# A change to a kernel

A Trainium2 kernel in raw Bass. Each change is traced through the code before it is run; then its result is given, and at the end why.

## The inputs

From the reference program:

~~~python
kernel_name = 'mk_adaln_d1_jaxref_r8_08b360'
_drawn_inputs = setup_inputs
def setup_inputs(seed: int=0):
    np.random.seed(seed)
    _w = jnp.asarray
    def _L0_attn_setup():
        import jax, jax.numpy as jnp
        import numpy as np
        B, S, HID = (2, 256, 256)
        NH, NKV, HD = (16, 4, 128)
        KV_DIM = NKV * HD
        key = jax.random.key(seed)
        ks = jax.random.split(key, 7)
        sc = 0.02
        return {'hidden_states': jax.random.normal(ks[0], (B, S, HID), dtype=jnp.float32), 'Wq': jax.random.normal(ks[1], (NH * HD, HID), dtype=jnp.float32) * sc, 'Wk': jax.random.normal(ks[2], (KV_DIM, HID), dtype=jnp.float32) * sc, 'Wv': jax.random.normal(ks[3], (KV_DIM, HID), dtype=jnp.float32) * sc, 'Wo': jax.random.normal(ks[4], (HID, NH * HD), dtype=jnp.float32) * sc, 'bo': jnp.zeros((HID,), dtype=jnp.float32)}
    _L0_attn_in = _L0_attn_setup()
    def _L0_ffn_setup():
        import jax, jax.numpy as jnp
        import numpy as np
        HIDDEN = 256
        INTER = 688
        LUT_SIZE = 16
        def _ghost_linear(x, idx, lut):
            w = lut[idx]
            return jnp.einsum('bsh,oh->bso', x, w)
        key = jax.random.key(seed)
        k_x, k_lut, k_g, k_u, k_d = jax.random.split(key, 5)
        x = jax.random.normal(k_x, (2, 512, HIDDEN), dtype=jnp.float32)
        lut = jax.random.normal(k_lut, (LUT_SIZE,), dtype=jnp.float32) * 0.02
        gate_idx = jax.random.randint(k_g, (INTER, HIDDEN), 0, LUT_SIZE, dtype=jnp.int32)
        up_idx = jax.random.randint(k_u, (INTER, HIDDEN), 0, LUT_SIZE, dtype=jnp.int32)
        down_idx = jax.random.randint(k_d, (HIDDEN, INTER), 0, LUT_SIZE, dtype=jnp.int32)
        return {'x': x, 'lut': lut, 'gate_idx': gate_idx, 'up_idx': up_idx, 'down_idx': down_idx}
    _L0_ffn_in = _L0_ffn_setup()
    _L0_c = _w((lambda *s: np.random.randn(*s).astype(np.float32) * 0.05)(4, 256))
    _L0_wmod = _w((lambda *s: np.random.randn(*s).astype(np.float32) * 0.05)(256, 6 * 256) * 256 ** (-0.5))
    _d = {'L0_attn_hidden_states': _L0_attn_in['hidden_states'], 'L0_attn_Wq': _L0_attn_in['Wq'], 'L0_attn_Wk': _L0_attn_in['Wk'], 'L0_attn_Wv': _L0_attn_in['Wv'], 'L0_attn_Wo': _L0_attn_in['Wo'], 'L0_attn_bo': _L0_attn_in['bo'], 'L0_ffn_lut': _L0_ffn_in['lut'], 'L0_ffn_gate_idx': _L0_ffn_in['gate_idx'], 'L0_ffn_up_idx': _L0_ffn_in['up_idx'], 'L0_ffn_down_idx': _L0_ffn_in['down_idx'], 'L0_c': _L0_c, 'L0_wmod': _L0_wmod}
    _x0 = _d['L0_attn_hidden_states']
    _d['L0_attn_hidden_states'] = jax.random.normal(jax.random.fold_in(jax.random.key(seed), 1), (4, 512, 256), dtype=_x0.dtype)
    del _x0
    return _d
def setup_inputs(seed=0):
    import zlib
    import numpy as np
    out = dict(_drawn_inputs(seed))
    spreads = {'L0_attn_bo': (0.0, 0.331)}
    factors = {'L0_attn_Wq': 4.878,
     'L0_attn_Wk': 4.669,
     'L0_attn_Wv': 3.856,
     'L0_attn_Wo': 3.871,
     'L0_ffn_lut': 5.442}
    for name, (base, spread) in spreads.items():
        noise = np.random.default_rng([zlib.crc32(name.encode()), seed]).standard_normal(out[name].shape)
        drawn = base * np.exp(spread * noise) if base else spread * noise
        out[name] = jnp.asarray(drawn.astype(out[name].dtype))
    for name, factor in factors.items():
        out[name] = (out[name] * factor).astype(out[name].dtype)
    return out
~~~

## The kernel

This version passes the check below. Parts that the changes do not touch are left out, as marked.

~~~python
from contextlib import ExitStack
import concourse.bass as bass
from concourse import mybir
F32 = mybir.dt.float32
F16 = mybir.dt.float16
I32 = mybir.dt.int32
ALU = mybir.AluOpType
ACT = mybir.ActivationFunctionType
AX = mybir.AxisListType
P = 128
NB, S, HID = 4, 512, 256
NG, NR, HD = 4, 4, 128
NT = S // P
NC = HID // P
NQ = NG * NR * HD
INTER = 688
FT = -(-INTER // P)
LAST_F = INTER - (FT - 1) * P
LUT = 16
STEPS = NG * NT
EPS = 1e-5
NEG = -3e38
SC = 64.0
# ... lines 24 to 27 left out
LAG_PV, LAG_O = 2, 3
PRING = 4
PTRING = 4
RING = 4
CHUNKS = [("k", 0), ("q", 0), ("v", 0), ("q", 1), ("o", 0), ("q", 2), ("o", 1), ("q", 3), ("o", 2), ("o", 3)]
CHUNKS_EARLY = 4
CHUNK_SLOTS = {1: [4], 2: [5], 4: [6], 5: [7], 7: [8], 8: [9]}
CH = NC * 512
HALF = INTER // 2
# ... lines 37 to 53 stand in the diff
    items = [("gu", w, 0, 0)]
    for n in range(1, FT):
        items += [("gu", w, n, 0), ("hh", w, n - 1, 0)]
    return items + [("hh", w, FT - 1, 0)]
def q_items(w, g):
    return [("k", w, g, 0)] + [("q", w, g, h) for h in range(NR)]
def fillers(first, last):
    f = [[] for _ in range(STEPS)]
    def put(slots, items):
        for n, it in enumerate(items):
# ... lines 64 to 79 left out
    for s in range(STEPS):
        if not first or s >= LAG_O:
            f[s].append(("o", 0 if s >= LAG_O else -1, (s - LAG_O) % STEPS, 0))
# ... lines 83 to 87 left out
def share(items, n):
    return [it for k, it in enumerate(items) if -(-(k + 1) * NR // len(items)) - 1 == n]
def back(b, s, k, first):
    if s - k >= STEPS or (first and s < k):
        return None
    return (b, s - k) if s >= k else (b - 1, s - k + STEPS)
# ... lines 94 to 96 left out
def to_multiply(b, s, n, first):
    return to_transpose(b, s, n - 2, first) if n >= 2 else to_transpose(b, s - 1, n + 2, first) if s else (
        None if first else to_transpose(b - 1, STEPS - 1, n + 2, False))
# ... lines 100 to 109 left out
def block_program(nc, x, wqT, wkT, wvT, woT, bo, lut, gate_iT, up_iT, down_iT, cT, wmod, out):
    with ExitStack() as ctx:
        def sb(name, shape, dt):
            return ctx.enter_context(nc.sbuf_tensor(name, shape, dt))
        def ps(name):
            return ctx.enter_context(nc.psum_tensor(name, [P, 512], F32))
        def sem(name):
            return ctx.enter_context(nc.semaphore(name))
        wq = sb("wq", [P, 2, NC, NQ], F16)
# ... lines 119 to 126 stand in the diff
        vS = sb("vS", [P, 2, 2, NT, 2 * HD], F16)
        pT = sb("pT", [P, PTRING, 2, NR * P], F16)
        oT = sb("oT", [P, 2, 2, NR, P], F16)
        hidT = sb("hidT", [P, 2, FT, S], F16)
        prob = sb("prob", [P, PRING, NR, S], F32)
        nmax = sb("nmax", [P, PRING, NR], F32)
        rsum = sb("rsum", [P, PRING, NR], F32)
        rinv = sb("rinv", [P, PRING, NR], F32)
        xn = [sb("xn1", [P, NT, HID], F32), sb("xn2", [P, NT, HID], F32)]
        x1 = sb("x1", [P, NT, HID], F32)
        acc = sb("acc", [P, NT, HID], F32)
        outb = sb("outb", [P, 2, HID], F32)
        hf = sb("hf", [P, 2, NC, S], F32)
        act_t = sb("act_t", [P, 2, S], F32)
        stats = sb("stats", [P, 2, NT, 6], F32)
        mv = sb("mv", [P, 2, NT, 2], F32)
        rstd = sb("rstd", [P, 2, NT], F32)
        nmr = sb("nmr", [P, 2, NT], F32)
        modT = sb("modT", [P, 4, NC, NB], F32)
        grow = sb("grow", [P, NB, 2, HID], F32)
        bo_row = sb("bo_row", [P, HID], F32)
        early = prob[:, 0:2, :, :].rearrange("p a h n -> p (a h n)")
        ident = sb("ident", [P, P], F32)
        mask = sb("mask", [P, S], F32)
# ... lines 151 to 162 stand in the diff
        flat = prob[:, 2:4, :, :].rearrange("p a h n -> p (a h n)")
        wm = flat[:, 0:NC * 6 * HID].rearrange("p (c n) -> p c n", c=NC)
        crep = flat[:, NC * 6 * HID:NC * 6 * HID + NC * NB * P].rearrange("p (c b n) -> p c b n", c=NC, b=NB)
        pt_ps = [ps("pt0"), ps("pt1")]
        ot_ps = [ps("ot0"), ps("ot1")]
        gen = [ps(f"gen{n}") for n in range(RING)]
        ident_set, mask_set, half_set, ident_0, mask_0 = (sem(n) for n in
                                                          ("ident_set", "mask_set", "half_set", "ident_0", "mask_0"))
        c_in, wm1_in, wm_in, lut_in, bo_in = (sem(n) for n in ("c_in", "wm1_in", "wm_in", "lut_in", "bo_in"))
        x_in, x1_in = sem("x_in"), sem("x1_in")
        early_in = [sem(f"early_in{n}") for n in range(CHUNKS_EARLY)]
        stage_in = [sem("stage_in0"), sem("stage_in1")]
        idx_in = [sem("idx_in0"), sem("idx_in1")]
        out_sent = [sem("out_sent0"), sem("out_sent1")]
        c_tanh, c_twice, c_silu, c_rep, mod_mm, mod_out = (sem(n) for n in
# ... lines 178 to 184 stand in the diff
        ot_hi, ot_lo, o_mm, o_add = sem("ot_hi"), sem("ot_lo"), sem("o_mm"), sem("o_add")
        q_mm, q_hi, q_lo = sem("q_mm"), sem("q_hi"), sem("q_lo")
        k_mm, k_hi, k_lo = sem("k_mm"), sem("k_hi"), sem("k_lo")
        v_mm, v_hi, v_lo = sem("v_mm"), sem("v_hi"), sem("v_lo")
        ln_stat = [sem("ln1_stat"), sem("ln2_stat")]
        ln_mv = [sem("ln1_mv"), sem("ln2_mv")]
        ln_eps = [sem("ln1_eps"), sem("ln2_eps")]
        ln_rstd = [sem("ln1_rstd"), sem("ln2_rstd")]
        ln_nmr = [sem("ln1_nmr"), sem("ln2_nmr")]
        ln_xn = [sem("ln1_xn"), sem("ln2_xn")]
        h_mm = [sem("h1_mm"), sem("h2_mm")]
        h_f = [sem("h1_f"), sem("h2_f")]
        h_hi = [sem("h1_hi"), sem("h2_hi")]
        h_lo = [sem("h1_lo"), sem("h2_lo")]
        x1_gate, x1_sum = sem("x1_gate"), sem("x1_sum")
        gu_mm, gu_tanh, gu_gate, gu_hid, hid_hi, hid_lo = (sem(n) for n in
                                                           ("gu_mm", "gu_tanh", "gu_gate", "gu_hid", "hid_hi", "hid_lo"))
        dn_mm, dn_gate, dn_out = sem("dn_mm"), sem("dn_gate"), sem("dn_out")
# ... lines 203 to 221 left out
        def _(sp):
            def load_chunk(n):
                kind, g = CHUNKS[n]
                if n >= CHUNKS_EARLY + 2:
                    sp.wait_ge(w_lo, n - 1)
                dst, there, _ = chunk_at(n)
                if kind == "o":
                    src = woT[g * NR * HD:(g + 1) * NR * HD, :].rearrange("(h d) n -> d h n", d=HD)
                    dst = dst.rearrange("p (h n) -> p h n", h=NR)
                else:
                    w = {"q": wqT, "k": wkT, "v": wvT}[kind]
                    src = w[:, g * 512:(g + 1) * 512].rearrange("(c p) n -> p c n", p=P)
                    dst = dst.rearrange("p (c n) -> p c n", c=NC)
                sp.dma_start(dst, src).then_inc(there, 16)
# ... lines 236 to 242 stand in the diff
                sp.dma_start(xn[0][:, :, :], x[b].rearrange("(t p) n -> p t n", p=P)).then_inc(x_in, 16)
            def store(b, i):
                sp.wait_ge(dn_out, NT * b + i + 1)
                sp.dma_start(out[b, i * P:(i + 1) * P, :], outb[:, i % 2, :]).then_inc(out_sent[i % 2], 16)
            sp.dma_start(cin[:, :, :], cT.rearrange("(c p) b -> p c b", p=P)).then_inc(c_in, 16)
            load_x(0)
            wv_d = wmod.rearrange("(c p) n -> p c n", p=P)
            sp.dma_start(wm[:, :, 0:2 * HID], wv_d[:, :, 0:2 * HID]).then_inc(wm1_in, 16)
            for n in range(2):
                load_chunk(n)
            sp.dma_start(wm[:, :, 2 * HID:6 * HID], wv_d[:, :, 2 * HID:6 * HID]).then_inc(wm_in, 16)
            for n in range(2, CHUNKS_EARLY + 2):
                load_chunk(n)
            sp.dma_start(bo_row[:, :], bo.rearrange("(o n) -> o n", o=1).broadcast_to([P, HID])).then_inc(bo_in, 16)
            sp.dma_start(lutb[:, :], lut.rearrange("(o n) -> o n", o=1).broadcast_to([P, LUT])).then_inc(lut_in, 16)
            def slots(b, first, last):
                if not last:
                    sp.wait_ge(h_mm[0], NC * b + NC)
                    load_x(b + 1)
                if first:
                    sp.dma_start(x1[:, :, :], x[b].rearrange("(t p) n -> p t n", p=P)).then_inc(x1_in, 16)
                    load_piece(0)
                    load_piece(1)
                    for s in range(STEPS):
# ... lines 267 to 276 stand in the diff
                    for r in range(2):
                        sp.wait_ge(out_sent[r], 16 * NT // 2 * b)
                    sp.dma_start(x1[:, :, :], x[b].rearrange("(t p) n -> p t n", p=P)).then_inc(x1_in, 16)
            def tail():
                for i in range(NT):
                    store(NB - 1, i)
                for r in range(2):
                    sp.wait_ge(out_sent[r], 16 * NB * NT // 2)
            batches(sp, slots, tail)
        @block.tensor
        def _(pe):
# ... lines 288 to 297 left out
            def split_product(dst, pairs, done):
                last = None
                for n, (w, m) in enumerate(pairs):
                    for k, (a, c) in enumerate(((0, 0), (0, 1), (1, 0))):
                        last = pe.matmul(dst, w(a), m(c), start=(n == 0 and k == 0),
                                         stop=(n == len(pairs) - 1 and k == 2))
                last.then_inc(done, 1)
            def scores(b, s, n):
                g, i = s // NT, TILE_OF[s % NT]
                head = NR * (STEPS * b + s) + n
# ... lines 308 to 313 left out
            def transposes(b, s, j):
                kt = key_tile(b, s, j)
                if j == 0:
                    pe.wait_ge(p_norm, STEPS * b + s + 1)
# ... lines 318 to 324 left out
            def values(b, s, j):
                g, i = s // NT, TILE_OF[s % NT]
                step = STEPS * b + s
# ... lines 328 to 332 left out
                for k, (a, c) in enumerate(((0, 0), (0, 1), (1, 0))):
# ... lines 334 to 336 left out
            def out_projection(b, s):
                step, g = STEPS * b + s, s // NT
                pe.wait_ge(ot_lo, step + 1)
                if isinstance(b, int) and b == 0:
                    pe.wait_ge(w_lo, CHUNKS.index(("o", g)) + 1)
                split_product(bank(o_add, step + 1)[:, 0:HID],
                              [(lambda a, n=n: oT[:, s % 2, a, n, :], lambda c, n=n: wo[:, c, g * NR + n, :])
                               for n in range(NR)], o_mm)
            def filler(kind, b, u, v):
                if kind == "o":
                    out_projection(b, u)
                elif kind == "mod":
                    dst = bank(mod_out, 2 * u + 2)
                    pe.wait_ge(wm_in if u else wm1_in, 16)
                    pe.wait_ge(c_silu, 1)
                    for m in range(2):
                        col = (3 * u + m) * HID
                        for c in range(NC):
                            for k in range(NC):
                                mm = pe.matmul(dst[:, (m * NC + c) * NB:(m * NC + c + 1) * NB],
# ... lines 357 to 359 left out
                elif kind == "row":
                    dst = bank(row_out, u + 1)
# ... lines 362 to 364 left out
                    for half, col in ((0, 2 * HID), (1, 5 * HID)):
                        for c in range(NC):
                            mm = pe.matmul(dst[:, half * HID:(half + 1) * HID], crep[:, c, u, :],
                                           wm[:, c, col:col + HID], start=(c == 0), stop=(c == NC - 1))
                    mm.then_inc(row_mm, 1)
                elif kind in ("h1", "h2"):
                    which = int(kind == "h2")
                    pe.wait_ge(ln_xn[which], NT * (b + 1))
                    dst = bank(h_f[which], NC * b + u + 1)
                    for t in range(NT):
                        mm = pe.transpose(dst[:, t * P:(t + 1) * P], xn[which][:, t, u * P:(u + 1) * P], ident[:, :])
                    mm.then_inc(h_mm[which], 1)
                elif kind in ("q", "k"):
                    pe.wait_ge(h_lo[0], NC * (b + 1))
                    if kind == "q":
                        if isinstance(b, int) and b == 0:
                            pe.wait_ge(w_lo, CHUNKS.index(("q", u)) + 1)
                        w, col, lo, count, done = wq, (u * NR + v) * HD, q_lo, NR * (NG * b + u) + v + 1, q_mm
                    else:
                        if isinstance(b, int) and b == 0:
                            pe.wait_ge(w_lo, CHUNKS.index(("k", 0)) + 1)
                        w, col, lo, count, done = wk, u * HD, k_lo, NG * b + u + 1, k_mm
                    split_product(bank(lo, count)[:, :],
                                  [(lambda a, c=c: w[:, a, c, col:col + HD], lambda m, c=c: hT[0][:, m, c, :])
                                   for c in range(NC)], done)
                elif kind == "v":
                    if isinstance(b, int) and b == 0:
                        pe.wait_ge(w_lo, CHUNKS.index(("v", 0)) + 1)
                    pe.wait_ge(h_lo[0], NC * (b + 1))
                    split_product(bank(v_lo, 2 * NT * b + NT * u + v + 1)[:, 0:2 * HD],
                                  [(lambda a, c=c: hT[0][:, a, c, v * P:(v + 1) * P],
                                    lambda m, c=c: wv[:, m, c, u * 2 * HD:(u + 1) * 2 * HD])
                                   for c in range(NC)], v_mm)
# ... lines 398 to 417 stand in the diff
            def attend(b, s, n, first):
                new, old = to_transpose(b, s, n, first), to_multiply(b, s, n, first)
                if new:
                    transposes(*new)
                if old:
                    values(*old)
            per_batch = {sc_max: NR * STEPS, v_lo: 2 * NT, o_add: STEPS, q_lo: NR * NG, k_lo: NG}
            start = []
            def slots(b, first, last):
                if not first:
# ... lines 428 to 430 left out
                    assert all(u is v for (u, _), (v, _) in zip(users, entry)) and (turn[0] - start[0]) % RING == 0
                    users[:] = [(u, n + per_batch[u] * (b - 1)) for u, n in entry]
                fill = fillers(first, last)
                for s in range(STEPS):
# ... lines 435 to 439 left out
            def tail():
                for s in range(STEPS, STEPS + LAG_O):
# ... lines 442 to 444 left out
                for kind, _, u, v in TAIL:
                    filler(kind, NB - 1, u, v)
            batches(pe, slots, tail)
        @block.scalar
        def _(act):
            def high(dst, src, ready, count, done, scale=1.0):
                act.wait_ge(ready, count)
                act.activation(dst, src, ACT.Copy, scale=scale).then_inc(done, 1)
            def split_weight(n):
                kind, g = CHUNKS[n]
# ... lines 455 to 460 stand in the diff
                src = xn[0] if which == 0 else x1
                act.activation(xn[which][:, i, :], src[:, i, :], ACT.Identity, bias=nmr[:, which, i:i + 1],
                               scale=rstd[:, which, i:i + 1]).then_inc(ln_xn[which], 1)
            def filler(kind, b, u, v, turn):
                if kind in ("h1", "h2"):
                    which = int(kind == "h2")
                    act.wait_ge(h_mm[which], NC * b + u + 1)
                    if u == 0 and isinstance(b, int) and b == 0 or which == 1:
# ... lines 469 to 471 left out
                    act.activation(hf[:, which, u, :], gen[turn][:, :], ACT.Identity,
                                   bias=modT[:, 2 * which, u, bass.ds(b, 1)],
                                   scale=modT[:, 2 * which + 1, u, bass.ds(b, 1)]).then_inc(h_f[which], 1)
                    act.wait_ge(h_f[which], NC * b + u + 1)
                    act.activation(hT[which][:, 0, u, :], hf[:, which, u, :], ACT.Copy).then_inc(h_hi[which], 1)
                elif kind == "q":
                    high(qT[:, u % 2, 0, v, :], gen[turn][:, :], q_mm, NR * (NG * b + u) + v + 1, q_hi, 1 / SC)
                elif kind == "k":
                    high(kT[:, u % 2, 0, :], gen[turn][:, :], k_mm, NG * b + u + 1, k_hi, 1 / SC)
                elif kind == "v":
                    high(vS[:, u, 0, v, :], gen[turn][:, 0:2 * HD], v_mm, 2 * NT * b + NT * u + v + 1, v_hi, 1 / SC)
                elif kind == "gu":
                    rows = P if u < FT - 1 else LAST_F
                    n = FT * b + u
                    act.wait_ge(gu_mm, 2 * n + 2)
                    if u >= 2:
                        act.wait_ge(hid_lo, n - 1)
                    act.activation(act_t[0:rows, u % 2, :], gen[turn][0:rows, :], ACT.Tanh,
                                   scale=0.5 / SC).then_inc(gu_tanh, 1)
# ... lines 491 to 496 stand in the diff
            for i in range(NT):
                normalise(0, 0, i)
            split_weight(1)
            turn = [0]
            for kind, db, u, v in PROLOGUE:
                filler(kind, db, u, v, turn[0] % RING)
                turn[0] += banks_of(kind)
            for n in range(2, CHUNKS_EARLY):
                split_weight(n)
            def high_probs(b, s, j):
# ... lines 507 to 510 left out
                high(pT[:, ring, 0, :], pt_ps[ring % 2][:, :], pt_mm, kt + 1, pt_hi, SC)
            def exponent(b, s, n):
                head = NR * (STEPS * b + s) + n
# ... lines 514 to 516 left out
                act.activation(p, p, ACT.Exp, bias=nmax[:, s % PRING, n:n + 1], scale=-1.0,
                               accum_out=rsum[:, s % PRING, n:n + 1]).then_inc(sc_exp, 1)
            def high_out(b, s):
                step = STEPS * b + s
                if not (isinstance(b, int) and step < 2):
                    act.wait_ge(o_mm, step - 1)
                high(oT[:, s % 2, 0, :, :], ot_ps[s % 2][:, :].rearrange("p (h n) -> p h n", h=NR),
                     pv_mm, key_tile(b, s, TILE_OF[s % NT]) + 1, ot_hi, 1 / SC)
            def attend(b, s, n, first):
                done, new = to_collect(b, s, n, first), to_transpose(b, s, n, first)
                if done:
                    high_out(*done)
                if new:
                    high_probs(*new)
            def slots(b, first, last):
                fill = fillers(first, last)
                for s in range(STEPS):
                    if first:
                        for n in CHUNK_SLOTS.get(s, []):
                            split_weight(n)
                    for n in range(NR):
                        attend(b, s, n, first)
                        exponent(b, s, n)
                        turn[0] += 1
                        if s == LN2_SLOT + 1 and not first:
                            normalise(1, b - 1, n)
                        if s == LN1_SLOT + 1 and not last:
                            normalise(0, b + 1, n)
# ... lines 545 to 550 stand in the diff
                        attend(NB - 1, s, n, False)
                    turn[0] += 1
                for i in range(NT):
                    normalise(1, NB - 1, i)
                for kind, _, u, v in TAIL:
                    filler(kind, NB - 1, u, v, turn[0] % RING)
                    turn[0] += banks_of(kind)
            batches(act, slots, tail)
        @block.vector
        def _(dve):
            def hold():
                dve.nop(nofuse=True)
            def low(dst, src, hi, ready, count, done, scale):
                dve.wait_ge(ready, count)
                dve.scalar_tensor_tensor(out=dst, in0=src, scalar=scale, in1=hi,
                                         op0=ALU.mult, op1=ALU.subtract).then_inc(done, 1)
# ... lines 567 to 595 stand in the diff
                    dve.wait_ge(x_in, 16 * (b + 1))
                dve.bn_stats(stats[:, which, i, :], src[:, i, :]).then_inc(ln_stat[which], 1)
                dve.wait_ge(ln_stat[which], NT * b + i + 1)
                hold()
                dve.bn_aggr(mv[:, which, i, :], stats[:, which, i, :]).then_inc(ln_mv[which], 1)
            def variance(which, b):
                dve.wait_ge(ln_mv[which], NT * (b + 1))
                dve.tensor_scalar(mv[:, which, :, 0], mv[:, which, :, 0], -1.0, None, ALU.mult)
                dve.tensor_scalar(mv[:, which, :, 1], mv[:, which, :, 1], EPS, None, ALU.add).then_inc(ln_eps[which], 1)
            def out_add(b, s, turn):
                g, i = s // NT, TILE_OF[s % NT]
                step = STEPS * b + s
# ... lines 608 to 612 left out
                dve.scalar_tensor_tensor(out=acc[:, i, :], in0=gen[turn][:, 0:HID], scalar=1 / SC,
# ... lines 614 to 629 left out
            def filler(kind, b, u, v, turn):
                if kind == "o":
                    out_add(b, u, turn)
                elif kind == "q":
                    low(qT[:, u % 2, 1, v, :], gen[turn][:, :], qT[:, u % 2, 0, v, :],
                        q_hi, NR * (NG * b + u) + v + 1, q_lo, 1 / SC)
                elif kind == "k":
                    low(kT[:, u % 2, 1, :], gen[turn][:, :], kT[:, u % 2, 0, :], k_hi, NG * b + u + 1, k_lo, 1 / SC)
                elif kind == "v":
                    low(vS[:, u, 1, v, :], gen[turn][:, 0:2 * HD], vS[:, u, 0, v, :],
                        v_hi, 2 * NT * b + NT * u + v + 1, v_lo, 1 / SC)
                elif kind == "mod":
# ... lines 642 to 646 left out
                elif kind == "row":
# ... lines 648 to 660 left out
                elif kind == "gu":
                    rows = P if u < FT - 1 else LAST_F
                    n = FT * b + u
                    t = act_t[0:rows, u % 2, :]
                    dve.wait_ge(gu_tanh, n + 1)
                    dve.scalar_tensor_tensor(out=t, in0=t, scalar=1.0, in1=gen[turn][0:rows, :],
                                             op0=ALU.add, op1=ALU.mult).then_inc(gu_gate, 1)
                    dve.wait_ge(gu_gate, n + 1)
                    dve.scalar_tensor_tensor(out=t, in0=t, scalar=0.5 / (SC * SC), in1=gen[(turn + 1) % RING][0:rows, :],
                                             op0=ALU.mult, op1=ALU.mult).then_inc(gu_hid, 1)
                elif kind == "dn":
                    n = NT * b + u
                    dve.wait_ge(dn_mm, n + 1)
                    if u >= 2:
                        dve.wait_ge(out_sent[u % 2], 32 * b + 16 * (u // 2))
                    dve.tensor_tensor(outb[:, u % 2, :], gen[turn][:, 0:HID], row(b, 1), ALU.mult).then_inc(dn_gate, 1)
                    dve.wait_ge(dn_gate, n + 1)
                    dve.tensor_tensor(outb[:, u % 2, :], outb[:, u % 2, :], x1[:, u, :], ALU.add).then_inc(dn_out, 1)
# ... lines 679 to 685 left out
                statistics(0, 0, i)
            variance(0, 0)
            split_weight(0)
            turn = [0]
            for kind, db, u, v in PROLOGUE:
                filler(kind, db, u, v, turn[0] % RING)
                turn[0] += banks_of(kind)
                if kind == "mod":
                    split_weight(1)
# ... lines 695 to 711 stand in the diff
            def maximum(b, s, n, first, turn):
                head = NR * (STEPS * b + s) + n
                keys = (TILE_OF[s % NT] + 1) * P
                dve.wait_ge(sc_mm, head + 1)
                if n == 0 and (s >= PRING or not first):
                    ob, os_ = (b, s - PRING) if s >= PRING else (b - 1, s - PRING + STEPS)
                    dve.wait_ge(pt_mm, key_tile(ob, os_, TILE_OF[os_ % NT]) + 1)
                if first and s == 0 and n == 0:
                    dve.wait_ge(mask_set, 1)
# ... lines 721 to 723 left out
                dve.tensor_tensor_reduce(out=prob[:, s % PRING, n, 0:keys], in0=gen[turn][:, 0:keys],
                                         in1=mask[:, S - keys:S], scale=-1.0, scalar=-NEG, op0=ALU.add, op1=ALU.min,
                                         accum_out=nmax[:, s % PRING, n:n + 1]).then_inc(sc_max, 1)
            def inverse(b, s):
                step = STEPS * b + s
# ... lines 729 to 732 left out
            def low_out(b, s):
                low(oT[:, s % 2, 1, :, :], ot_ps[s % 2][:, :].rearrange("p (h n) -> p h n", h=NR), oT[:, s % 2, 0, :, :],
                    ot_hi, STEPS * b + s + 1, ot_lo, 1 / SC)
            def attend(b, s, n, first):
                done, new = to_collect(b, s, n, first), to_transpose(b, s, n, first)
                if done:
                    low_out(*done)
                if new:
                    low_probs(*new)
            def slots(b, first, last):
                fill = fillers(first, last)
                for s in range(STEPS):
                    if first:
                        for n in CHUNK_SLOTS.get(s, []):
                            split_weight(n)
                    for n in range(NR):
                        maximum(b, s, n, first, turn[0] % RING)
                        turn[0] += 1
                        if n == 0 and not (first and s == 0):
                            inverse(*((b, s - 1) if s else (b - 1, STEPS - 1)))
                        attend(b, s, n, first)
                        for kind, db, u, v in share(fill[s], n):
# ... lines 755 to 762 stand in the diff
                        statistics(0, b + 1, s - LN1_SLOT + NT)
                    if s == LN1_SLOT and not last:
                        variance(0, b + 1)
            def tail():
                inverse(NB - 1, STEPS - 1)
                for s in range(STEPS, STEPS + LAG_O):
                    for n in range(NR):
                        attend(NB - 1, s, n, False)
                    out_add(NB - 1, s - LAG_O, turn[0] % RING)
                    turn[0] += 1
                variance(1, NB - 1)
                for kind, _, u, v in TAIL:
                    filler(kind, NB - 1, u, v, turn[0] % RING)
                    turn[0] += banks_of(kind)
            batches(dve, slots, tail)
        @block.gpsimd
        def _(pool):
            pool.memset(ident[:, :], 0.0).then_inc(ident_0, 1)
# ... lines 781 to 786 stand in the diff
                pool.wait_ge(ln_eps[which], b + 1)
                if not (isinstance(b, int) and b == 0):
                    pool.wait_ge(ln_xn[which], NT * b)
                pool.tensor_tensor(rstd[:, which, :], mv[:, which, :, 1], mhalf[:, :], ALU.pow).then_inc(ln_rstd[which], 1)
                pool.wait_ge(ln_rstd[which], b + 1)
                pool.tensor_tensor(nmr[:, which, :], mv[:, which, :, 0], rstd[:, which, :], ALU.mult).then_inc(ln_nmr[which], 1)
            def filler(kind, b, u, v):
                if kind in ("h1", "h2"):
                    which = int(kind == "h2")
                    pool.wait_ge(h_hi[which], NC * b + u + 1)
                    pool.tensor_tensor(hT[which][:, 1, u, :], hf[:, which, u, :], hT[which][:, 0, u, :],
                                       ALU.subtract).then_inc(h_lo[which], 1)
                elif kind == "hh":
                    rows = P if u < FT - 1 else LAST_F
                    pool.wait_ge(hid_hi, FT * b + u + 1)
                    pool.tensor_tensor(hidT[0:rows, 1, u, :], act_t[0:rows, u % 2, :], hidT[0:rows, 0, u, :],
                                       ALU.subtract).then_inc(hid_lo, 1)
            def divide(b, s):
                keys = (TILE_OF[s % NT] + 1) * P
                pool.wait_ge(p_inv, STEPS * b + s + 1)
# ... lines 807 to 812 stand in the diff
            pool.affine_select(out=mask[:, S - P:S], in_=mask[:, S - P:S], compare_op=ALU.is_ge, fill=NEG, base=0,
                               pattern=[[-1, P]], channel_multiplier=1).then_inc(mask_set, 1)
            for kind, db, u, v in PROLOGUE:
                filler(kind, db, u, v)
            def slots(b, first, last):
                fill = fillers(first, last)
                for s in range(STEPS):
                    if not (first and s == 0):
                        divide(*((b, s - 1) if s else (b - 1, STEPS - 1)))
# ... lines 822 to 827 stand in the diff
                        root(0, b + 1)
            def tail():
                divide(NB - 1, STEPS - 1)
                root(1, NB - 1)
                for kind, _, u, v in TAIL:
                    filler(kind, NB - 1, u, v)
            batches(pool, slots, tail)
_INS = [("x", "L0_attn_hidden_states"), ("wqT", "L0_attn_Wq"), ("wkT", "L0_attn_Wk"), ("wvT", "L0_attn_Wv"),
        ("woT", "L0_attn_Wo"), ("bo", "L0_attn_bo"), ("lut", "L0_ffn_lut"), ("gate_iT", "L0_ffn_gate_idx"),
        ("up_iT", "L0_ffn_up_idx"), ("down_iT", "L0_ffn_down_idx"), ("cT", "L0_c"), ("wmod", "L0_wmod")]
def kernel(**inputs):
# ... lines 839 to 847 left out
        args.append(nc.dram_tensor(short, a.shape, mybir.dt.from_np(a.dtype), kind="ExternalInput").ap())
    args.append(nc.dram_tensor("y", (NB, S, HID), F32, kind="ExternalOutput").ap())
    block_program(nc, *args)
    return run(nc, [arrays], core_ids=[0]).results[0]["y"]
~~~

## The check

Each version is built for the chip and then run in the instruction-level simulator with its race detector on. The run must end, and the outputs must be finite and agree with the reference within bounds. A version can fail by a data race, a semaphore race, a deadlock, NaN or inf, wrong values, a read of memory that it has not written, or a refusal by the build. The simulator fills memory that was never written with NaN and refuses most reads of bytes that still belong to an earlier tile.

## Change 1, to the kernel above

~~~diff
--- before.py
+++ after.py
@@ -37,17 +37,23 @@
 PIECES = ([("gate", c, h * HALF, HALF, P) for h in range(2) for c in range(NC)]
           + [("up", c, h * HALF, HALF, P) for h in range(2) for c in range(NC)]
           + [("down", f, 0, HID, P if f < FT - 1 else LAST_F) for f in range(FT)])
-LOOKUP = [("bit", 1, 0, 0, False), ("bit", 2, 0, 0, False), ("bit", 3, 0, 0, False), ("bit", 0, 0, 0, True),
-          ("pair", 0, 0, 0, True), ("pair", 1, 1, 0, False), ("pair", 2, 2, 0, False), ("pair", 3, 3, 0, False),
-          ("choose", 0, 1, 1, False), ("choose", 2, 3, 1, False), ("pair", 1, 4, 0, False), ("pair", 3, 5, 0, False),
-          ("choose", 0, 2, 2, False), ("pair", 4, 7, 0, False), ("pair", 2, 6, 0, False), ("choose", 1, 3, 1, False),
-          ("choose", 2, 4, 1, False), ("choose", 1, 2, 2, True), ("choose", 0, 1, 3, True)]
-LOOKUPS = len(LOOKUP) * len(PIECES)
+ON_DVE = [("choose01", 0), ("choose23", 0), ("choose02", 0), ("bit0", 1), ("choose45", 0), ("choose67", 0),
+          ("bit1", 1), ("choose46", 0), ("bit2", 1), ("choose04", 0)]
+ON_ACT = [(f"pair{k}", 0) for k in range(LUT // 2)] + [("bit3", 0), ("high", -1)]
+ACT_LEAD = 6
+MASK_BIT = {"choose01": 1, "choose23": 1, "choose45": 1, "choose67": 1, "choose02": 2, "choose46": 2, "choose04": 3}
+def in_order(ops, ahead):
+    return [(len(ops) * n + k - ahead, op, n + d) for n in range(-1, len(PIECES) + 1) for k, (op, d) in enumerate(ops)
+            if 0 <= n + d < len(PIECES)]
+DVE_LOOKUPS, ACT_LOOKUPS = in_order(ON_DVE, 0), in_order(ON_ACT, ACT_LEAD)
+LOOKUP_BEGIN = min(DVE_LOOKUPS[0][0], ACT_LOOKUPS[0][0])
+LOOKUP_END = max(DVE_LOOKUPS[-1][0], ACT_LOOKUPS[-1][0]) + 1
 LOOKUP_SLOT = 1
-def lookups(s, n):
-    quarters = NR * (STEPS - LOOKUP_SLOT)
-    q = NR * (s - LOOKUP_SLOT) + n
-    return range(q * LOOKUPS // quarters, (q + 1) * LOOKUPS // quarters) if q >= 0 else ()
+def lookups(ops, s, n):
+    quarters, q = NR * (STEPS - LOOKUP_SLOT), NR * (s - LOOKUP_SLOT) + n
+    return [o for o in ops if (o[0] - LOOKUP_BEGIN) * quarters // (LOOKUP_END - LOOKUP_BEGIN) == q]
+def done(ops, name, piece):
+    return [o[1:] for o in ops].index((name, piece)) + 1
 LN2_SLOT = 3
 LN1_SLOT = 9
 def gu_items(w):
@@ -119,8 +125,8 @@
         wk = sb("wk", [P, 2, NC, NG * HD], F16)
         wv = sb("wv", [P, 2, NC, NG * HD], F16)
         wo = sb("wo", [P, 2, NG * NR, HID], F16)
-        wffn = {"gate": sb("wg", [P, NC, INTER, 2], F16), "up": sb("wu", [P, NC, INTER, 2], F16),
-                "down": sb("wd", [P, FT, HID, 2], F16)}
+        wffn = {"gate": sb("wg", [P, 2, NC, INTER], F16), "up": sb("wu", [P, 2, NC, INTER], F16),
+                "down": sb("wd", [P, 2, FT, HID], F16)}
         hT = [sb("h1T", [P, 2, NC, S], F16), sb("h2T", [P, 2, NC, S], F16)]
         qT = sb("qT", [P, 2, 2, NR, S], F16)
         kT = sb("kT", [P, 2, 2, S], F16)
@@ -151,12 +157,17 @@
         mhalf = sb("mhalf", [P, NT], F32)
         stage = sb("stage", [P, 2, CH], F32)
         idx = sb("idx", [P, 2, HALF], I32)
-        spare = hidT[:, :, :, :].rearrange("p a f s -> p (a f s)").bitcast(I32)
-        bits = spare[:, 0:3 * HALF].rearrange("p (k n) -> p k n", k=3)
-        pick = spare[:, 3 * HALF:7 * HALF].rearrange("p (k n) -> p k n", k=4)
+        spare = hidT[:, :, :, :].rearrange("p a f s -> p (a f s)").bitcast(F32)
+        spare = [spare[:, k * HALF:(k + 1) * HALF] for k in range(8)]
+        slot_of = {k + 1: spare[k] for k in range(6)}
+        slot_of[7] = outb[:, :, :].rearrange("p a n -> p (a n)")[:, 0:HALF]
+        result = spare[6:8]
+        bits = [act_t[:, k, 0:HALF].bitcast(I32) for k in range(2)]
+        bits += [xn[1][:, k, :].rearrange("p t n -> p (t n)")[:, 0:HALF].bitcast(I32)
+                 for k in (slice(0, 2), slice(2, 4))]
         lutb = sb("lutb", [P, LUT], F32)
-        lutp = sb("lutp", [P, LUT, 2], F16)
-        lutx = sb("lutx", [P, LUT // 2], I32)
+        lutd = sb("lutd", [P, LUT // 2], F32)
+        seven = sb("seven", [P, 1], F32)
         cin = sb("cin", [P, NC, NB], F32)
         cth = sb("cth", [P, NC, NB], F32)
         csl = sb("csl", [P, NC, NB], F32)
@@ -178,7 +189,8 @@
                                                            ("c_tanh", "c_twice", "c_silu", "c_rep", "mod_mm", "mod_out"))
         row_mm, row_sgn, row_out = sem("row_mm"), sem("row_sgn"), sem("row_out")
         w_hi, w_lo = sem("w_hi"), sem("w_lo")
-        lut_table, lut_step = sem("lut_table"), sem("lut_step")
+        lut_table, lut_dve, lut_act, lut_low, seven_set = (sem(n) for n in
+                                                           ("lut_table", "lut_dve", "lut_act", "lut_low", "seven_set"))
         sc_mm, sc_max, sc_exp, p_rs, p_inv, p_norm = (sem(n) for n in
                                                       ("sc_mm", "sc_max", "sc_exp", "p_rs", "p_inv", "p_norm"))
         pt_mm, pt_hi, pt_lo, pv_mm = sem("pt_mm"), sem("pt_hi"), sem("pt_lo"), sem("pv_mm")
@@ -236,7 +248,8 @@
             def load_piece(n):
                 kind, t, c0, cn, rows = PIECES[n]
                 if n >= 2:
-                    sp.wait_ge(lut_step, len(LOOKUP) * (n - 1))
+                    sp.wait_ge(lut_dve, done(DVE_LOOKUPS, "bit2", n - 2))
+                    sp.wait_ge(lut_act, done(ACT_LOOKUPS, "bit3", n - 2))
                 src = {"gate": gate_iT, "up": up_iT, "down": down_iT}[kind]
                 sp.dma_start(idx[0:rows, n % 2, 0:cn], src[t * P:t * P + rows, c0:c0 + cn]).then_inc(idx_in[n % 2], 16)
             def load_x(b):
@@ -267,10 +280,10 @@
                         for n in CHUNK_SLOTS.get(s, []):
                             if n >= CHUNKS_EARLY + 2:
                                 load_chunk(n)
-                        for n in range(2, len(PIECES)):
-                            if any(m % len(LOOKUP) == 0 and m // len(LOOKUP) == n - 1
-                                   for q in range(NR) for m in lookups(s, q)):
-                                load_piece(n)
+                        for q in range(NR):
+                            for _, op, n in lookups(ACT_LOOKUPS, s, q):
+                                if op == "bit3" and n + 2 < len(PIECES):
+                                    load_piece(n + 2)
                 else:
                     for i in range(NT):
                         store(b - 1, i)
@@ -398,20 +411,19 @@
                 elif kind == "gu":
                     rows = P if u < FT - 1 else LAST_F
                     pe.wait_ge(h_lo[1], NC * (b + 1))
-                    pe.wait_ge(lut_step, len(LOOKUP) * ((1 + (u * P + rows > HALF)) * NC + 2 * NC))
+                    pe.wait_ge(lut_low, len(PIECES))
                     for name, read in (("gate", gu_gate), ("up", gu_hid)):
                         dst = bank(read, FT * b + u + 1)
                         w = wffn[name]
                         split_product(dst[0:rows, :],
-                                      [(lambda a, c=c: w[:, c, u * P:u * P + rows, a],
+                                      [(lambda a, c=c: w[:, a, c, u * P:u * P + rows],
                                         lambda m, c=c: hT[1][:, m, c, :]) for c in range(NC)], gu_mm)
                 elif kind == "dn":
                     pe.wait_ge(hid_lo, FT * (b + 1))
-                    pe.wait_ge(lut_step, LOOKUPS)
                     rows = [P if f < FT - 1 else LAST_F for f in range(FT)]
                     split_product(bank(dn_gate, NT * b + u + 1)[:, 0:HID],
                                   [(lambda a, f=f: hidT[0:rows[f], a, f, u * P:(u + 1) * P],
-                                    lambda m, f=f: wffn["down"][0:rows[f], f, :, m]) for f in range(FT)], dn_mm)
+                                    lambda m, f=f: wffn["down"][0:rows[f], m, f, :]) for f in range(FT)], dn_mm)
             pe.wait_ge(ident_set, 1)
             for kind, db, u, v in PROLOGUE:
                 filler(kind, db, u, v)
@@ -455,6 +467,29 @@
                 dst = chunk_view(kind, g, 0)
                 act.wait_ge(*chunk_at(n)[1:])
                 act.activation(dst, chunk_stage(kind, n), ACT.Copy, scale=SC).then_inc(w_hi, 1)
+            def lookup(op, n):
+                kind, t, c0, cn, rows = PIECES[n]
+                if op == "high":
+                    act.wait_ge(lut_dve, done(DVE_LOOKUPS, "choose04", n))
+                    act.activation(wffn[kind][0:rows, 0, t, c0:c0 + cn], result[n % 2][0:rows, 0:cn],
+                                   ACT.Copy).then_inc(lut_act, 1)
+                    return
+                freed = {"pair1": "choose01", "pair2": "choose02", "pair3": "choose02", "pair4": "choose04",
+                         "pair5": "choose04", "pair6": "choose04", "pair7": "choose04", "bit3": "choose04"}
+                if n and op in freed:
+                    act.wait_ge(lut_dve, done(DVE_LOOKUPS, freed[op], n - 1))
+                if op == "bit3":
+                    act.activation(bits[3][0:rows, 0:cn], idx[0:rows, n % 2, 0:cn], ACT.Relu,
+                                   bias=seven[0:rows, :]).then_inc(lut_act, 1)
+                    return
+                k = int(op[-1])
+                if k == 0:
+                    act.wait_ge(lut_dve, done(DVE_LOOKUPS, "bit0", n))
+                    if n >= 2:
+                        act.wait_ge(lut_low, n - 1)
+                dst = slot_of[k] if k else result[n % 2]
+                act.activation(dst[0:rows, 0:cn], bits[0][0:rows, 0:cn], ACT.Identity,
+                               bias=lutb[0:rows, 2 * k:2 * k + 1], scale=lutd[0:rows, k:k + 1]).then_inc(lut_act, 1)
             def normalise(which, b, i):
                 if i == 0:
                     act.wait_ge(ln_nmr[which], b + 1)
@@ -491,6 +526,7 @@
                 elif kind == "hh":
                     rows = P if u < FT - 1 else LAST_F
                     high(hidT[0:rows, 0, u, :], act_t[0:rows, u % 2, :], gu_hid, FT * b + u + 1, hid_hi)
+            act.wait_ge(seven_set, 1)
             act.wait_ge(c_in, 16)
             act.activation(cth[:, :, :], cin[:, :, :], ACT.Tanh, scale=0.5).then_inc(c_tanh, 1)
             split_weight(0)
@@ -545,6 +581,9 @@
                         for kind, db, u, v in share(fill[s], n):
                             filler(kind, b + db, u, v, turn[0] % RING)
                             turn[0] += banks_of(kind)
+                        if first:
+                            for _, op, m in lookups(ACT_LOOKUPS, s, n):
+                                lookup(op, m)
             def tail():
                 for s in range(STEPS, STEPS + LAG_O):
                     for n in range(NR):
@@ -567,29 +606,30 @@
             def split_weight(n):
                 kind, g = CHUNKS[n]
                 low(chunk_view(kind, g, 1), chunk_stage(kind, n), chunk_view(kind, g, 0), w_hi, n + 1, w_lo, SC)
-            def lookup(m):
-                n, k = m // len(LOOKUP), m % len(LOOKUP)
+            def lookup(op, n):
                 kind, t, c0, cn, rows = PIECES[n]
-                op, x, y, bit, strict = LOOKUP[k]
-                src = idx[0:rows, n % 2, 0:cn]
-                def slot(j):
-                    if j:
-                        return pick[0:rows, j - 1, 0:cn]
-                    return wffn[kind][0:rows, t, c0:c0 + cn, :].rearrange("p n two -> p (n two)").bitcast(I32)
-                if k == 0:
-                    dve.wait_ge(idx_in[n % 2], 16 * (n // 2 + 1))
-                if m >= 2 or m and strict:
-                    dve.wait_ge(lut_step, m if strict else m - 1)
-                if op == "bit" and x:
-                    ins = dve.tensor_scalar(bits[0:rows, x - 1, 0:cn], src, 1 << x, None, ALU.bitwise_and)
-                elif op == "bit":
-                    ins = dve.tensor_scalar(src, src, 31, 31, ALU.logical_shift_left, ALU.arith_shift_right)
-                elif op == "pair":
-                    ins = dve.tensor_scalar(slot(x), src, lutx[0:rows, y:y + 1], lutw[0:rows, 2 * y:2 * y + 1],
-                                            ALU.bitwise_and, ALU.bitwise_xor)
-                else:
-                    ins = dve.copy_predicated(slot(x), bits[0:rows, bit - 1, 0:cn], slot(y))
-                ins.then_inc(lut_step, 1)
+                if op.startswith("bit"):
+                    k = int(op[-1])
+                    if k == 0:
+                        dve.wait_ge(idx_in[n % 2], 16 * (n // 2 + 1))
+                        if n:
+                            dve.wait_ge(lut_act, done(ACT_LOOKUPS, "pair7", n - 1))
+                    elif n:
+                        dve.wait_ge(lut_dve, done(DVE_LOOKUPS, {1: "choose67", 2: "choose46"}[k], n - 1))
+                    dve.tensor_scalar(bits[k][0:rows, 0:cn], idx[0:rows, n % 2, 0:cn], 1 << k, None,
+                                      ALU.bitwise_and).then_inc(lut_dve, 1)
+                    return
+                x, y = int(op[-2]), int(op[-1])
+                made = {"choose01": "pair1", "choose23": "pair3", "choose45": "pair5", "choose67": "pair7",
+                        "choose04": "bit3"}
+                chosen = {"choose01": "bit1", "choose02": "choose23", "choose46": "choose67", "choose04": "choose46"}
+                if op in made:
+                    dve.wait_ge(lut_act, done(ACT_LOOKUPS, made[op], n))
+                if op in chosen:
+                    dve.wait_ge(lut_dve, done(DVE_LOOKUPS, chosen[op], n))
+                dst = slot_of[x] if x else result[n % 2]
+                dve.copy_predicated(dst[0:rows, 0:cn], bits[MASK_BIT[op]][0:rows, 0:cn],
+                                    slot_of[y][0:rows, 0:cn]).then_inc(lut_dve, 1)
             def statistics(which, b, i):
                 src = xn[0] if which == 0 else x1
                 if which == 0 and i == 0:
@@ -695,17 +735,12 @@
             for n in range(2, CHUNKS_EARLY):
                 split_weight(n)
             dve.tensor_copy(crep[:, :, :, :], csl[:, :, :].unsqueeze(3).broadcast_to([P, NC, NB, P])).then_inc(c_rep, 1)
-            lutw = lutp[:, :, :].rearrange("p n two -> p (n two)").bitcast(I32)
-            pairs = lutw.rearrange("p (k two) -> p k two", two=2)
+            pairs = lutb[:, :].rearrange("p (k two) -> p k two", two=2)
             dve.wait_ge(lut_in, 16)
             dve.tensor_scalar(lutb[:, :], lutb[:, :], SC, None, ALU.mult).then_inc(lut_table, 1)
             dve.wait_ge(lut_table, 1)
-            dve.tensor_copy(lutp[:, :, 0], lutb[:, :]).then_inc(lut_table, 1)
+            dve.tensor_tensor(lutd[:, :], pairs[:, :, 1], pairs[:, :, 0], ALU.subtract).then_inc(lut_table, 1)
             dve.wait_ge(lut_table, 2)
-            dve.tensor_tensor(lutp[:, :, 1], lutb[:, :], lutp[:, :, 0], ALU.subtract).then_inc(lut_table, 1)
-            dve.wait_ge(lut_table, 3)
-            dve.tensor_tensor(lutx[:, :], pairs[:, :, 0], pairs[:, :, 1], ALU.bitwise_xor).then_inc(lut_table, 1)
-            dve.wait_ge(lut_table, 4)
             def low_probs(b, s, j):
                 ring = in_batch(s, j) % PTRING
                 low(pT[:, ring, 1, :], pt_ps[ring % 2][:, :], pT[:, ring, 0, :], pt_hi, key_tile(b, s, j) + 1, pt_lo, SC)
@@ -755,8 +790,8 @@
                             filler(kind, b + db, u, v, turn[0] % RING)
                             turn[0] += banks_of(kind)
                         if first:
-                            for m in lookups(s, n):
-                                lookup(m)
+                            for _, op, m in lookups(DVE_LOOKUPS, s, n):
+                                lookup(op, m)
                     if s == LN2_SLOT and not first:
                         variance(1, b - 1)
                     if LN1_SLOT - NT <= s < LN1_SLOT and not last:
@@ -781,6 +816,7 @@
             pool.wait_ge(ident_0, 1)
             pool.affine_select(out=ident[:, :], in_=ident[:, :], compare_op=ALU.not_equal, fill=1.0, base=0,
                                pattern=[[-1, P]], channel_multiplier=1).then_inc(ident_set, 1)
+            pool.memset(seven[:, :], -7.0).then_inc(seven_set, 1)
             pool.memset(mhalf[:, :], -0.5).then_inc(half_set, 1)
             pool.wait_ge(half_set, 1)
             def root(which, b):
@@ -807,6 +843,12 @@
                 p = prob[:, s % PRING, :, 0:keys]
                 pool.tensor_tensor(p, p, rinv[:, s % PRING, :].unsqueeze(2).broadcast_to([P, NR, keys]),
                                    ALU.mult).then_inc(p_norm, 1)
+            def lookup_low(n):
+                kind, t, c0, cn, rows = PIECES[n]
+                pool.wait_ge(lut_act, done(ACT_LOOKUPS, "high", n))
+                w = wffn[kind]
+                pool.tensor_tensor(w[0:rows, 1, t, c0:c0 + cn], result[n % 2][0:rows, 0:cn],
+                                   w[0:rows, 0, t, c0:c0 + cn], ALU.subtract).then_inc(lut_low, 1)
             root(0, 0)
             pool.memset(mask[:, :], 0.0).then_inc(mask_0, 1)
             pool.wait_ge(mask_0, 1)
@@ -822,6 +864,10 @@
                     for n in range(NR):
                         for kind, db, u, v in share(fill[s], n):
                             filler(kind, b + db, u, v)
+                        if first:
+                            for _, op, m in lookups(ACT_LOOKUPS, s, n):
+                                if op == "high":
+                                    lookup_low(m)
                     if s == LN2_SLOT and not first:
                         root(1, b - 1)
                     if s == LN1_SLOT and not last:
~~~

### Trace

1. The hunks, in order.
- Constants: `LOOKUP` gives way to `ON_DVE` (10 ops a piece) and `ON_ACT` (10 ops a piece, `ACT_LEAD = 6`), with `in_order`, `lookups(ops, s, n)` and `done(...)`.
- Buffers: `wffn` becomes [P, 2, tiles, n]. `hidT` is cut into eight F32 parts (six slots and two results). `slot_of[7]` lies in `outb`, `bits` in `act_t` and `xn[1]`. `lutd` and `seven` are new.
- Semaphores: `lut_step` goes; `lut_dve`, `lut_act`, `lut_low` and `seven_set` come.
- SP: `load_piece` waits on `lut_dve` and `lut_act`, and is placed by the `bit3` slots.
- PE: "gu" waits for `lut_low` to reach 14. "dn" loses its `LOOKUPS` wait. Weight views are reindexed.
- ACT: `lookup` makes pairs, `bit3` and `high`. It is called at the end of each quarter of the first batch.
- DVE: `lookup` makes bits and choices, and the table code changes.
- Pool: `seven` is set, and `lookup_low` is added.

2. Sizes. `HALF` is 344 and `FT` is 6, so `PIECES` has 4 + 4 + 6 = 14 entries. `hidT` has 2 * 6 * 512 * 2 = 12288 bytes a partition, and eight F32 parts need 8 * 344 * 4 = 11008, so they fit. `outb` gives 512 F32 for 344. Each `act_t` row gives 512, and each pair of `xn[1]` tiles gives 512. All hold.

3. Times. DVE op k of piece base n has time 10n + k; ACT op k has 10n + k - 6. The first is `bit0` of piece 0 (n = -1, k = 3, d = 1) at -7, and ACT's first is `pair0` at -6, so `LOOKUP_BEGIN` is -7. The last is `high` of piece 13 (n = 14) at 143, so `LOOKUP_END` is 144. A quarter is q = (time + 7) * 60 // 151. The last is 150 * 60 // 151 = 59, which is slot 15, quarter 3. No op falls outside.

4. Are the values sound? The mask of `choose01` is `bits[1]`, that of `choose02` is `bits[2]`, that of `choose04` is `bits[3]` = Relu(idx - 7), nonzero from 8 up. `pair{k}` is lutb[2k] + bit0 * lutd[k], with `lutd` the difference of the scaled odd and even entries. Bits 0 to 3 then pick entry idx. `copy_predicated` replaces `dst` by the upper slot where the mask is set. The table is guarded on ACT by `act.wait_ge(lut_dve, done(DVE_LOOKUPS, "bit0", n))`, since `bit0` follows `dve.wait_ge(lut_table, 2)`. Values agree.

5. Is ACT's reuse of slots guarded? Slot 1 waits for `choose01`, slots 2 and 3 for `choose02`, slots 4 to 7 and `bits[3]` for `choose04`, each of piece n - 1. The result pair waits for `lut_low` at n - 1, the subtract of piece n - 2; its `high` has been read by then as well. `bits[0]` is rewritten after `pair7` of n - 1. `bits[1]` and `bits[2]` wait for `choose67` and `choose46`. No unguarded overwrite shows.

6. DVE waits on ACT, by time, for piece n. `choose01` (10n) waits for `pair1` (10n - 5). `choose23` (10n + 1) waits for `pair3` (10n - 3). `choose45` (10n + 4) waits for `pair5` (10n - 1). `choose67` (10n + 5) waits for `pair7` (10n + 1). `choose04` (10n + 9) waits for `bit3` (10n + 2). `bit0` (10n - 7) waits for `pair7` of n - 1 (10n - 9). All point backward.

7. ACT waits on DVE. `pair0` (10n - 6) waits for `bit0` (10n - 7), backward. `pair1` (10n - 5) waits for `choose01` of n - 1 (10n - 10), backward. `pair2` (10n - 4) waits for `choose02` (10n - 8), backward. `pair4` (10n + 4 - 6 = 10n - 2) waits for `choose04` of n - 1, at 10(n - 1) + 9 = 10n - 1. This one points forward by one time unit. `pair5` is at 10n - 1, level with it.

8. Does one unit matter? Inside one quarter it would not: both engines run lookups last in a quarter, after `attend` and the fillers. So the quarters decide.
- n = 1: `pair4` at 8 gives 15 * 60 = 900, 900 // 151 = 5. `choose04` of piece 0 at 9 gives 960 // 151 = 6.
- n = 7: `pair4` at 68 gives 4500 // 151 = 29; `choose04` of 6 at 69 gives 4560 // 151 = 30.
- n = 13: `pair4` at 128 gives 8100 // 151 = 53; `choose04` of 12 gives 8160 // 151 = 54.
In general (600n + 300) mod 151 is 149 - 4n, from 145 down to 97. Adding 60 passes 151 every time. So `pair4` always sits in slot s = n + 1, quarter 1, and the choice it awaits in quarter 2 of that slot on DVE.

9. Can DVE reach quarter 2's lookups while ACT stands at the end of quarter 1? For n = 1, ACT waits for `lut_dve` at 13: three bits of piece 0, then ten ops ending in `choose04`. DVE has issued 12 by then. Before the thirteenth, DVE runs `maximum(b, 2, 2, ...)`, `attend(b, 2, 2, first)` and `share(fill[2], 2)`. `maximum` needs only PE's scores, whose earlier bank readers lie in quarters already served. `attend` runs `low_probs(*new)`, which waits for `pt_hi` at `key_tile(b, s, j) + 1`. The increment comes from ACT's `high_probs(*new)`, called in ACT's `attend` with the same arguments in quarter 2, behind the blocked `pair4`. "q", "k" and "v" fillers repeat this through `q_hi`, `k_hi` and `v_hi`.

10. Is there such work in quarter 2 for at least one slot from 2 to 14? The bodies of `to_transpose`, `TILE_OF` and part of `fillers` are left out. `keys = (TILE_OF[s % NT] + 1) * P` and the output per tile make `TILE_OF` cover the four tiles. Each `attend` makes at most one new transpose, and the widest tile needs four of them, against four quarters a slot. `share` also gives quarter 2 an item for any list of three or more. Thirteen successive slots all free of ACT-dependent work there is implausible. Once one has it, ACT waits for DVE and DVE for ACT. The Trainium skill describes the ScalarE and VectorE queues as strict FIFO, so neither can pass its blocked instruction.

11. The rest. SP's `load_piece(n + 2)` sits with `bit3` of n and needs only DVE and ACT progress. `lookup_low` runs on Pool, all operands in SBUF. "dn" without its wait is covered, since "gu" already waited for `lut_low` at 14 on the same PE queue. `seven` is set on Pool and awaited before ACT's first use.

12. Weighing. Data order and values look sound. The forward wait of `pair4` crosses a quarter boundary for all thirteen pieces after the first, so a cycle between ACT and DVE is expected early in the first batch, on every schedule. The remaining doubt is what the left-out schedule puts in quarter 2. The forecast is a deadlock.

Verdict before the run: it deadlocks (chance of passing: 6 in 100).

### Result

The version deadlocked.

~~~text
DeadlockException: Deadlock detected!
simulate(): machine quiescent with 38 timeline(s) still parked — deadlock:
  core 0 I-470: parked on SemWait { wait: SyncWait { sync_type: semaphore, id: 146, ant_name: Some("pt_lo"), wait_mode: sem_ge_imm, wait_value: Some(3), wait_reg: None }, receive_overhead_ns: 29 }
  core 0 I-5077: parked on SemWait { wait: SyncWait { sync_type: semaphore, id: 134, ant_name: Some("lut_dve"), wait_mode: sem_ge_imm, wait_value: Some(13), wait_reg: None }, receive_overhead_ns: 8 }
[cut]
~~~

## Trying a fix

Steps 7 to 9 found it: `lut_dve` at 13 is ACT's `pair4` of piece 1 awaiting `choose04` of piece 0. `pt_lo` at 3 fits DVE's blocked `low_probs`. The lead must put `pair4` no earlier than that choice; `ACT_LEAD = 5` is the smallest shift.

~~~diff
--- before.py
+++ after.py
@@ -41,5 +41,5 @@
           ("bit1", 1), ("choose46", 0), ("bit2", 1), ("choose04", 0)]
 ON_ACT = [(f"pair{k}", 0) for k in range(LUT // 2)] + [("bit3", 0), ("high", -1)]
-ACT_LEAD = 6
+ACT_LEAD = 5
 MASK_BIT = {"choose01": 1, "choose23": 1, "choose45": 1, "choose67": 1, "choose02": 2, "choose46": 2, "choose04": 3}
 def in_order(ops, ahead):
~~~

Now `pair4` and the awaited `choose04` share time 10n - 1, hence a quarter, where lookups come last on both engines. DVE's waits still point backward; the tightest, `bit0` at 10n - 7, needs `pair7` at 10n - 8. `LOOKUP_END` becomes 145, and the last op has 151 * 60 // 152 = 59, still inside. Pool's `lookup_low` moves with `high`. The risk is a value or race fault that the deadlock hid. Chance of passing: 87 in 100.

The patched version passed the check.

The run confirms the one-line patch in the simulator; it was not run on a chip. It cures the fault: `pair4` and the `choose04` it awaits now always share a quarter. It gives up one time unit of ACT's lead and keeps every part of the change. Another place to mend is a second slot 4 by piece parity, outside `hidT`, whose 1280 spare bytes a partition are short of 1376.

## Why change 1 failed

The rule is that an in-order engine may wait only for an op whose producer can reach it without the waiter's later work. It comes from the code's wait order and the strict FIFO of ScalarE and VectorE in the Trainium skill; a chip would hang too. Before the change, DVE ran every lookup itself, in one sequence counted by `lut_step`, so no lookup waited for ACT.

The trace in hindsight. The forecast was right. Steps 7 and 8 decided it, and the awaited value in step 9 matches the message. Step 10 rested on left-out lines (`to_transpose`, `TILE_OF`, part of `fillers`) and called the absence of ACT-dependent work implausible rather than showing its place. The result settles that the cycle closes at the first such wait, piece 1. It does not show which ACT result DVE awaited. The patched version passed with the waits and buffers unchanged, so no race or wrong value lay hidden behind the deadlock in this check.

To carry over. When two in-order engines share a slotted schedule interleaved with other handshakes, compute for each cross-engine wait the slot of waiter and producer; a wait on an op placed in a later slot deadlocks if the producer needs the waiter's work in between.
